# A change to a kernel

A Trainium2 kernel in Tile for eight cores. Each change is traced through the code before it is run; then its result is given, and at the end why.

## The inputs

From the reference program:

~~~python
kernel_name = 'mk_conv_seq_d1_conv_nchw512_aa349c'
_drawn_inputs = setup_float32
def setup_float32(seed: int = 0):
    np.random.seed(seed)
    _w = jnp.asarray
    def _rec_inputs():
        import jax
        import jax.numpy as jnp
        _gk = jax.random.key(0)
        x = -0.000125 + 0.9999 * jax.random.normal(jax.random.fold_in(_gk, 1), (4, 512, 128, 128), jnp.float32)
        return x
    x = _rec_inputs()
    def _L0_conv_setup():
        import jax, jax.numpy as jnp
        import numpy as np
        DIM = 512
        NB = 8
        BS = DIM // NB
        MODES = (64, 33)
        LAM = 0.01
        B, H, W = (4, 128, 128)
        def _complex_linear(zr, zi, wr, wi, br, bi):
            yr = jnp.einsum('bhwni,nij->bhwnj', zr, wr) - jnp.einsum('bhwni,nij->bhwnj', zi, wi) + br
            yi = jnp.einsum('bhwni,nij->bhwnj', zr, wi) + jnp.einsum('bhwni,nij->bhwnj', zi, wr) + bi
            return (yr, yi)
        def _softshrink(y, lam):
            return jnp.sign(y) * jnp.maximum(jnp.abs(y) - lam, 0.0)
        key = jax.random.key(0)
        ks = jax.random.split(key, 10)
        f32 = jnp.float32
        return {'x': jax.random.normal(ks[0], (B, DIM, H, W), dtype=f32), 'w1_real': jax.random.normal(ks[1], (NB, BS, BS), dtype=f32) * 0.02, 'w1_imag': jax.random.normal(ks[2], (NB, BS, BS), dtype=f32) * 0.02, 'b1_real': jax.random.normal(ks[3], (NB, BS), dtype=f32) * 0.02, 'b1_imag': jax.random.normal(ks[4], (NB, BS), dtype=f32) * 0.02, 'w2_real': jax.random.normal(ks[5], (NB, BS, BS), dtype=f32) * 0.02, 'w2_imag': jax.random.normal(ks[6], (NB, BS, BS), dtype=f32) * 0.02, 'b2_real': jax.random.normal(ks[7], (NB, BS), dtype=f32) * 0.02, 'b2_imag': jax.random.normal(ks[8], (NB, BS), dtype=f32) * 0.02, 'fuse_w': jax.random.normal(ks[9], (DIM, DIM), dtype=f32) * 0.02}
    _L0_conv_all = _L0_conv_setup()
    _L0_conv_in = {k: v for k, v in _L0_conv_all.items() if k in ('w1_real', 'w1_imag', 'b1_real', 'b1_imag', 'w2_real', 'w2_imag', 'b2_real', 'b2_imag', 'fuse_w', )}
    del _L0_conv_all
    return {
        "x": x,
        "L0_conv_w1_real": _L0_conv_in["w1_real"],
        "L0_conv_w1_imag": _L0_conv_in["w1_imag"],
        "L0_conv_b1_real": _L0_conv_in["b1_real"],
        "L0_conv_b1_imag": _L0_conv_in["b1_imag"],
        "L0_conv_w2_real": _L0_conv_in["w2_real"],
        "L0_conv_w2_imag": _L0_conv_in["w2_imag"],
        "L0_conv_b2_real": _L0_conv_in["b2_real"],
        "L0_conv_b2_imag": _L0_conv_in["b2_imag"],
        "L0_conv_fuse_w": _L0_conv_in["fuse_w"],
    }
def setup_float32(seed=0):
    import zlib
    import numpy as np
    out = dict(_drawn_inputs(seed))
    spreads = {}
    factors = {'L0_conv_w1_real': 8.0,
     'L0_conv_w1_imag': 8.0,
     'L0_conv_b1_real': 8.0,
     'L0_conv_b1_imag': 8.0,
     'L0_conv_w2_real': 8.0,
     'L0_conv_w2_imag': 8.0,
     'L0_conv_b2_real': 8.0,
     'L0_conv_b2_imag': 8.0}
    for name, (base, spread) in spreads.items():
        noise = np.random.default_rng([zlib.crc32(name.encode()), seed]).standard_normal(out[name].shape)
        drawn = base * np.exp(spread * noise) if base else spread * noise
        out[name] = jnp.asarray(drawn.astype(out[name].dtype))
    for name, factor in factors.items():
        out[name] = (out[name] * factor).astype(out[name].dtype)
    return out
def setup_inputs():
    return {k: jnp.asarray(v).astype(jnp.bfloat16) for k, v in setup_float32(0).items()}
~~~

## The kernel

This version passes the check below.

~~~python
from contextlib import ExitStack
import numpy as np
import ml_dtypes
from concourse import bass, mybir
from concourse.libnrt import PhysicalAddress, get_dma_mask_from_physical, logical_to_physical_core_id
ET = mybir.EngineType
ACT = mybir.ActivationFunctionType
ALU = mybir.AluOpType
BF = mybir.dt.bfloat16
F32 = mybir.dt.float32
GROUP = [list(range(8))]
LAM = 0.01
KW, KH = 33, 64
KWP = 5
def input_shard_spec():
    blk = (("core_a", "core_b", "hbm"), None, None)
    bias = (("core_a", "core_b", "hbm"), None)
    return {
        "L0_conv_w1_real": blk, "L0_conv_w1_imag": blk, "L0_conv_w2_real": blk, "L0_conv_w2_imag": blk,
        "L0_conv_b1_real": bias, "L0_conv_b1_imag": bias, "L0_conv_b2_real": bias, "L0_conv_b2_imag": bias,
    }
def _tables():
    n = np.arange(128)
    s = 1.0 / np.sqrt(128.0)
    th = 2 * np.pi * np.outer(n, np.arange(KH)) / 128
    tw = 2 * np.pi * np.outer(n, np.arange(KW)) / 128
    fh = np.concatenate([np.cos(th), -np.sin(th)], 1) * s
    fh2 = np.concatenate([np.concatenate([fh[p::2], fh[p::2]], 0) for p in (0, 1)], 1)
    fw = np.concatenate([np.cos(tw), np.sin(tw)], 1) * s
    ident = np.eye(128)
    c, i = np.cos(th).T * s, np.sin(th).T * s
    gri = np.concatenate([np.concatenate([c, -i], 0), np.concatenate([i, c], 0)], 1)
    gir = np.concatenate([np.concatenate([-i, c], 0), np.concatenate([c, i], 0)], 1)
    iw = np.zeros((128, 128))
    for kw in range(KW):
        a = (1.0 if kw == 0 else 2.0) * s
        iw[2 * kw] = a * np.cos(tw[:, kw])
        iw[2 * kw + 1] = -a * np.sin(tw[:, kw])
    return np.concatenate([fh2, fw, ident, gri, gir, iw], 1).astype(ml_dtypes.bfloat16)
def _phys(arm, rank):
    return logical_to_physical_core_id(arm.logical - arm.logical % 8 + rank, arm.node_id_4)
def kernel(tc, ins, outs):
    nc = tc.nc
    out = outs[0]
    x = ins["x"]
    tab_d = nc.inline_tensor(_tables(), name="tab")
    pid = nc.partition_id()
    with ExitStack() as es:
        pool = lambda name, bufs, **k: es.enter_context(tc.tile_pool(name=name, bufs=bufs, **k))
        const = pool("const", 1)
        p_t1 = pool("t1", 1)
        p_ck = pool("ck", 2)
        p_ex = pool("ex", 1)
        p_mine = pool("mine", 4)
        ps_a = pool("psa", 4, space=bass.MemoryType.PSUM)
        ps_o = pool("pso", 2, space=bass.MemoryType.PSUM)
        ps_f = pool("psf", 1, space=bass.MemoryType.PSUM)
        tab = const.tile([128, tab_d.shape[1]], BF, name="tabs")
        fh, cw, sw, ident = tab[:, 0:256], tab[:, 256:289], tab[:, 289:322], tab[:, 322:450]
        gri, gir, iw = tab[:, 450:706], tab[:, 706:962], tab[0:80, 962:1090]
        xa = const.tile([128, 32, 2, 128], BF, name="xa")
        xs_t = [const.tile([128, 4, 2048], BF, name=f"xs{i}") for i in range(2)]
        stage = const.tile([128, 2048], BF, name="stage")
        NS = 3
        slots_t = [const.tile([128, 7, 1024], BF, name=f"slots{i}") for i in range(NS)]
        dr_t = [const.tile([128, 8, KWP * KH], BF, name=f"dr{i}") for i in range(2)]
        gd_t = [const.tile([80, 16, 512], BF, name=f"gd{i}") for i in range(2)]
        def load_xa(b, n=1):
            w = 32 // n
            for g in range(n):
                for half in range(2):
                    nc.sync.dma_start(
                        out=xa[64 * half:64 * half + 64, w * g:w * g + w, :, :].rearrange("p c r w -> p c (r w)"),
                        in_=x[b, bass.ds(pid * 64 + 32 * half + w * g, w), :, :].rearrange("c (p r) w -> p c (r w)", r=2))
        def load_xs(b):
            for ct in range(0, 4, 2):
                nc.sync.dma_start(
                    out=xs_t[b % 2][:, ct:ct + 2, :],
                    in_=x[b, 128 * ct:128 * ct + 256, bass.ds(pid * 16, 16), :].rearrange("(t c) h w -> c t (h w)", t=2))
        def piece(kind, b, p, skip0):
            buf = xa if kind == "xa" else xs_t[b % 2]
            if kind == "xa":
                nc.vector.memset(buf[:, 8 * p:8 * p + 8, 0, 0:1], 0.0)
            else:
                nc.vector.memset(buf[:, p, 0:1], 0.0)
            def go(rank):
                if kind == "xa":
                    for half in range(2):
                        c0 = rank * 64 + 32 * half + 8 * p
                        nc.sync.dma_start(
                            out=buf[64 * half:64 * half + 64, 8 * p:8 * p + 8, :, :].rearrange("p c r w -> p c (r w)"),
                            in_=x[b, bass.ds(c0, 8), :, :].rearrange("c (p r) w -> p c (r w)", r=2))
                else:
                    nc.sync.dma_start(
                        out=buf[:, p, :], in_=x[b, 128 * p:128 * p + 128, bass.ds(rank * 16, 16), :].rearrange("c h w -> c (h w)"))
            if skip0:
                for arm in tc.SwitchCoreId([ET.SP], n=128):
                    if arm.logical % 8:
                        go(arm.logical % 8)
            else:
                go(pid)
        feeds = []
        def feed_credit(kind, b):
            f = len(feeds)
            feeds.append((kind, b))
            buf = xa if kind == "xa" else xs_t[b % 2]
            first = 4 if kind == "xa" else 1
            for arm in tc.SwitchCoreId([ET.Pool], n=128):
                if arm.logical % 8 == 0:
                    masks = [get_dma_mask_from_physical(int(arm) % 128, _phys(arm, k)) for k in range(first, first + 4)]
                    total = sum(bin(m).count("1") for m in masks)
                    for i, m in enumerate(masks):
                        pa = PhysicalAddress.from_phys(_phys(arm, first + i), node_id=arm.node_id_4)
                        cc.remote_sem_update(s_fcredit[f], pid=pa.pnc, routing_id=pa.rid, release=[buf[:]] if i == 0 else [],
                                             dma_engine_mask=m, local_sem=l_fcredit)
                    cc.wait_inc(l_fcredit, total, block_collective=True)
        def feed():
            f = len(feeds) - 1
            kind, b = feeds[f]
            buf = xa if kind == "xa" else xs_t[b % 2]
            first = 4 if kind == "xa" else 1
            for arm in tc.SwitchCoreId([ET.Pool, ET.SP], n=128):
                rank = arm.logical % 8
                here, root = int(arm) % 128, _phys(arm, 0)
                q = rank - first
                if rank == 0:
                    total = sum(bin(get_dma_mask_from_physical(_phys(arm, k), here)).count("1") for k in range(first, first + 4))
                    cc.wait_inc(s_feed[f], total, acquire=[buf[:]])
                    continue
                mine = 0 <= q < 4
                if mine:
                    if kind == "xa":
                        for half in range(2):
                            c0 = 32 * half + 8 * q
                            nc.sync.dma_start(
                                out=stage[64 * half:64 * half + 64, :].rearrange("p (c f) -> p c f", c=8),
                                in_=x[b, c0:c0 + 8, :, :].rearrange("c (p r) w -> p c (r w)", r=2))
                    else:
                        nc.sync.dma_start(out=stage[:], in_=x[b, 128 * q:128 * q + 128, 0:16, :].rearrange("c h w -> c (h w)"))
                if mine:
                    mask = get_dma_mask_from_physical(here, root)
                    back = get_dma_mask_from_physical(root, here)
                    cc.wait_inc(s_fcredit[f], bin(back).count("1"), block_collective=True)
                    pa = PhysicalAddress.from_phys(root, node_id=arm.node_id_4)
                    src = stage[:].rearrange("p (c r w) -> p c r w", c=8, r=2) if kind == "xa" else stage[:]
                    dst = buf[:, 8 * q:8 * q + 8, :, :] if kind == "xa" else buf[:, q, :]
                    cc.remote_dma(dst, src, remote_sem=s_feed[f], pid=pa.pnc, routing_id=pa.rid, dma_engine_mask=mask, local_sem=l_feed[f])
        def feed_settle():
            f = len(feeds) - 1
            first = 4 if feeds[f][0] == "xa" else 1
            for arm in tc.SwitchCoreId([ET.Pool], n=128):
                if 0 <= arm.logical % 8 - first < 4:
                    mask = get_dma_mask_from_physical(int(arm) % 128, _phys(arm, 0))
                    cc.wait_inc(l_feed[f], bin(mask).count("1"), acquire_for_writing=[stage[:]], block_collective=True)
        flip = [0]
        def evict(o, i):
            flip[0] ^= 1
            if flip[0]:
                nc.scalar.copy(out=o, in_=i)
            else:
                nc.vector.tensor_copy(o, i)
        es.enter_context(tc.manual_schedule(engines={ET.PE, ET.Activation, ET.DVE, ET.SP, ET.Pool}))
        cc = es.enter_context(tc.collective(
            replica_groups=GROUP, shared_outs=[t[:] for t in slots_t + dr_t + gd_t + xs_t + [xa]], sems=8 * NS + 25))
        left = list(cc.sems)
        take = lambda n: [left.pop(0) for _ in range(n)]
        s_data = [take(7) for _ in range(NS)]
        s_credit, s_x1, s_x2 = take(NS), take(4), take(4)
        l_data, l_x, s_feed, s_fcredit = take(4), take(2), take(3), take(3)
        l_credit, l_fcredit = take(1)[0], take(1)[0]
        l_feed = take(3)
        BL = nc.gpsimd.remote_dma_broadcast_local_sem_inc
        open_x = []
        def settle_x():
            while open_x:
                sem, src = open_x.pop()
                cc.wait_inc(sem, BL, acquire_for_writing=[src], block_collective=True)
        warm = const.tile([128, 1], F32, name="warm")
        nc.vector.memset(warm[:], 0.0)
        nc.scalar.activation(warm[:], warm[:], ACT.Gelu)
        nc.sync.dma_start(out=tab[:, 0:256], in_=tab_d[:, 0:256])
        load_xa(0, 4)
        nc.sync.dma_start(out=tab[:, 256:1090], in_=tab_d[:, 256:1090])
        w1 = const.tile([128, 128], BF, name="w1")
        w2 = const.tile([128, 128], BF, name="w2")
        bb = const.tile([128, 2], BF, name="bb")
        for w, r, i in ((w1, "L0_conv_w1_real", "L0_conv_w1_imag"), (w2, "L0_conv_w2_real", "L0_conv_w2_imag")):
            nc.gpsimd.dma_start(out=w[0:64, 0:64], in_=ins[r][0, :, :])
            nc.gpsimd.dma_start(out=w[64:128, 64:128], in_=ins[r][0, :, :])
            nc.gpsimd.dma_start(out=w[0:64, 64:128], in_=ins[i][0, :, :])
            nc.gpsimd.dma_start(out=w[64:128, 0:64], in_=ins[i][0, :, :])
        for col, r, i in ((0, "L0_conv_b1_real", "L0_conv_b1_imag"), (1, "L0_conv_b2_real", "L0_conv_b2_imag")):
            nc.gpsimd.dma_start(out=bb[0:64, col:col + 1], in_=ins[r][0, :].unsqueeze(1))
            nc.gpsimd.dma_start(out=bb[64:128, col:col + 1], in_=ins[i][0, :].unsqueeze(1))
        fwt = [p_mine.tile([128, 2, 512], BF, name="mine") for _ in range(2)]
        for t in range(2):
            nc.sync.dma_start(out=fwt[t][:], in_=ins["L0_conv_fuse_w"][256 * t:256 * t + 256, :].rearrange("(t p) c -> p t c", p=128))
        dd = const.tile([128, 8 * KWP, KH], BF, name="dd")
        nc.gpsimd.memset(dd[:], 0.0)
        b1 = const.tile([128, 1], F32, name="b1")
        b2p = const.tile([128, 1], F32, name="b2p")
        b2m = const.tile([128, 1], F32, name="b2m")
        wt = const.tile([128, 4, 512], BF, name="wt")
        wn = const.tile([128, 2, 4, 512], BF, name="wn")
        def prep_small():
            for w in (w1, w2):
                nc.vector.tensor_scalar(out=w[64:128, 0:64], in0=w[64:128, 0:64], scalar1=-1.0, scalar2=None, op0=ALU.mult)
            nc.vector.tensor_copy(b1[:], bb[:, 0:1])
            nc.vector.tensor_scalar(out=b2p[:], in0=bb[:, 1:2], scalar1=-LAM, scalar2=None, op0=ALU.add)
            nc.vector.tensor_scalar(out=b2m[:], in0=bb[:, 1:2], scalar1=LAM, scalar2=None, op0=ALU.add)
        def prep_fuse(ct):
            sl = slice(128 * ct, 128 * ct + 128)
            ps = ps_a.tile([128, 512], F32, name="ps")
            for ot in range(4):
                o = slice(128 * ot, 128 * ot + 128)
                nc.tensor.matmul(ps[:, o], lhsT=fwt[ot // 2][:, ot % 2, sl], rhs=ident, start=True, stop=True)
            nc.scalar.copy(out=wn[:, 0, ct, :], in_=ps[:])
            nc.vector.tensor_copy(wt[:, ct, :], ps[:])
            nc.vector.tensor_tensor(out=wt[:, ct, sl], in0=ps[:, sl], in1=ident, op=ALU.add)
            if ct % 2:
                two = slice(ct - 1, ct + 1)
                nc.sync.dma_start(out=wn[64:128, 1, two, :], in_=wn[0:64, 0, two, :])
                nc.sync.dma_start(out=wn[0:64, 1, two, :], in_=wn[64:128, 0, two, :])
        def s1(b):
            t1 = p_t1.tile([128, KH, 3, 64], BF, name="t1")
            def neg(q):
                nc.vector.tensor_scalar(out=t1[:, :, 2, 8 * q:8 * q + 8], in0=t1[:, :, 0, 8 * q:8 * q + 8], scalar1=-1.0, scalar2=None, op0=ALU.mult)
                nc.vector.tensor_scalar(out=t1[:, :, 2, 32 + 8 * q:40 + 8 * q], in0=t1[:, :, 0, 32 + 8 * q:40 + 8 * q], scalar1=-1.0, scalar2=None, op0=ALU.mult)
            def step(g):
                pa = [ps_a.tile([128, 4, 2, KH], F32, name="ps") for _ in range(2)]
                for j in range(4):
                    for r in range(2):
                        for half in range(2):
                            p = slice(64 * half, 64 * half + 64)
                            nc.tensor.matmul(pa[half][:, j, :, :], lhsT=xa[p, 4 * g + j, r, :], rhs=fh[p, 128 * r:128 * r + 128], start=r == 0, stop=r == 1)
                for half in range(2):
                    c = slice(32 * half + 4 * g, 32 * half + 4 * g + 4)
                    evict(t1[:, :, 0:2, c].rearrange("w k r c -> w r k c"), pa[half][:].rearrange("w c r k -> w r k c"))
                if g % 2:
                    neg(g // 2)
            return t1, [lambda g=g: step(g) for g in range(8)]
        def s2_mlp(b, t1):
            zs, hs = {}, {}
            def s2(g):
                ps = ps_a.tile([128, 8, KW], F32, name="ps")
                z = p_ck.tile([128, 8, KW], BF, name="z", bufs=4)
                for j in range(8):
                    kh = 8 * g + j
                    nc.tensor.matmul(ps[:, j, :], lhsT=t1[:, kh, 0:2, :], rhs=cw, start=True, stop=False)
                    nc.tensor.matmul(ps[:, j, :], lhsT=t1[:, kh, 1:3, :], rhs=sw, start=False, stop=True)
                nc.scalar.copy(out=z[:], in_=ps[:])
                zs[g] = z
            def l1(g):
                ps = ps_a.tile([128, 8, KW], F32, name="ps")
                h = p_ck.tile([128, 8, KW], BF, name="h", bufs=2)
                nc.tensor.matmul(ps[:], lhsT=w1[:], rhs=zs[g][:], start=True, stop=True)
                nc.scalar.activation(h[:], ps[:], ACT.Gelu, bias=b1[:], scale=1.0)
                hs[g] = h
            def l2(g):
                h = hs.pop(g)
                ps = ps_a.tile([128, 8, KW], F32, name="ps")
                r1 = p_ck.tile([128, 8, KW], BF, name="r1", bufs=2)
                r2 = p_ck.tile([128, 8, KW], BF, name="r2", bufs=3)
                nc.tensor.matmul(ps[:], lhsT=w2[:], rhs=h[:], start=True, stop=True)
                nc.scalar.activation(r1[:], ps[:], ACT.Relu, bias=b2p[:], scale=1.0)
                nc.vector.tensor_scalar(out=r2[:], in0=ps[:], scalar1=b2m[:], scalar2=0.0, op0=ALU.add, op1=ALU.min)
                hs["r", g] = r1, r2
            def diff(g):
                r1, r2 = hs["r", g]
                nc.vector.tensor_tensor(out=r2[:], in0=r2[:], in1=zs.pop(g)[:], op=ALU.subtract)
            def total(g):
                r1, r2 = hs.pop(("r", g))
                nc.vector.tensor_tensor(out=dd[:, 0:KW, 8 * g:8 * g + 8].rearrange("c w h -> c h w"), in0=r1[:], in1=r2[:], op=ALU.add)
            def step(i):
                if i < 8:
                    s2(i)
                if 0 <= i - 1 < 8:
                    l1(i - 1)
                if 0 <= i - 2 < 8:
                    l2(i - 2)
                if 0 <= i - 3 < 8:
                    total(i - 3)
                if 0 <= i - 2 < 8:
                    diff(i - 2)
                if i == 9:
                    total(7)
            return [lambda i=i: step(i) for i in range(10)]
        def exchange1(b):
            dr = dr_t[b % 2]
            settle_x()
            inc = cc.remote_dma_broadcast_einops(
                dr[:], dd[:].rearrange("p (s k) h -> p s (k h)", s=8), remote_sem=s_x1[b], rearrange="R p S f -> S p R f", local_sem=l_x[0])
            open_x.append((l_x[0], dd[:]))
            cc.wait_inc(s_x1[b], inc, acquire=[dr[:]])
        def fuse(b):
            st = {}
            def fstep(k):
                dr = dr_t[b % 2]
                if k == 0:
                    st["gs"] = p_ex.tile([128, KWP * 2, 512], BF, name="gs")
                two = k + 1 < KWP
                px = ps_f.tile([128, 512], F32, name="px")
                py = ps_f.tile([128, 512], F32, name="py")
                lo, hi = slice(0, 64), slice(64, 128)
                for R in range(8):
                    s0, s1_ = slice(k * KH, k * KH + KH), slice((k + 1) * KH, (k + 2) * KH)
                    f = dict(start=R == 0, stop=R == 7)
                    nc.tensor.matmul(px[lo, :], lhsT=dr[lo, R, s0], rhs=wn[lo, R % 2, R // 2, :], **f)
                    nc.tensor.matmul(py[hi, :], lhsT=dr[hi, R, s0], rhs=wn[hi, 1 - R % 2, R // 2, :], **f)
                    if two:
                        nc.tensor.matmul(px[hi, :], lhsT=dr[lo, R, s1_], rhs=wn[lo, R % 2, R // 2, :], **f)
                        nc.tensor.matmul(py[lo, :], lhsT=dr[hi, R, s1_], rhs=wn[hi, 1 - R % 2, R // 2, :], **f)
                f0 = p_ck.tile([128, 512], BF, name="f0")
                nc.scalar.copy(out=f0[lo, :], in_=px[lo, :])
                nc.vector.tensor_copy(f0[hi, :], py[hi, :])
                st[k] = (f0, gri)
                if two:
                    f1 = p_ck.tile([128, 512], BF, name="f1")
                    nc.scalar.copy(out=f1[lo, :], in_=py[lo, :])
                    nc.vector.tensor_copy(f1[hi, :], px[hi, :])
                    st[k + 1] = (f1, gir)
            def gstep(k):
                f, tb = st[k]
                for ri in range(2):
                    ps = ps_a.tile([128, 512], F32, name="ps")
                    nc.tensor.matmul(ps[:], lhsT=tb[:, 128 * ri:128 * ri + 128], rhs=f[:], start=True, stop=True)
                    evict(st["gs"][:, 2 * k + ri, :], ps[:])
            def send():
                gd = gd_t[b % 2]
                settle_x()
                inc = cc.remote_dma_broadcast_einops(
                    gd[:], st["gs"][:], remote_sem=s_x2[b], rearrange="R (S a) j o -> S (R j) a o", local_sem=l_x[1])
                open_x.append((l_x[1], st["gs"][:]))
                cc.wait_inc(s_x2[b], inc, acquire=[gd[:]])
            F = lambda k: (lambda: fstep(k))
            G = lambda *ks: (lambda: [gstep(k) for k in ks])
            return [F(0), F(2), G(0, 1), F(4), G(2, 3), G(4), send]
        def emit(b):
            st = {}
            def dense(i):
                ot, ch = i // 4, i % 4
                o = slice(128 * ot, 128 * ot + 128)
                ps = ps_o.tile([128, 512], F32, name="po")
                for ct in range(4):
                    nc.tensor.matmul(ps[:], lhsT=wt[:, ct, o], rhs=xs_t[b % 2][:, ct, 512 * ch:512 * ch + 512], start=ct == 0, stop=False)
                st[i] = ps
            def fin(i):
                ot, ch = i // 4, i % 4
                o = slice(128 * ot, 128 * ot + 128)
                gd = gd_t[b % 2]
                if ch % 2 == 0:
                    st["m"] = p_mine.tile([128, 1024], BF, name="mine")
                mine = st["m"]
                ps = st.pop(i)
                for r in range(4):
                    nc.tensor.matmul(ps[:, 128 * r:128 * r + 128], lhsT=gd[:, 4 * ch + r, o], rhs=iw, start=False, stop=r == 3)
                evict(mine[:, 512 * (ch % 2):512 * (ch % 2) + 512], ps[:])
                if ch % 2:
                    gather(b, ot, ch // 2, mine)
            def step(i):
                if i + 1 < 16:
                    dense(i + 1)
                fin(i)
            return [lambda: dense(0)] + [lambda i=i: step(i) for i in range(16)]
        turn = [0]
        LAG = 2
        mines = []
        def gather(b, ot, hf, mine):
            n = turn[0]
            turn[0] += 1
            mines.append(mine)
            slots, data, credit = slots_t[n % NS], s_data[n % NS], s_credit[n % NS]
            for arm in tc.SwitchCoreId([ET.Pool, ET.SP], n=128):
                rank = arm.logical % 8
                here, root = int(arm) % 128, _phys(arm, 0)
                if rank == 0:
                    masks = [get_dma_mask_from_physical(here, _phys(arm, k)) for k in range(1, 8)]
                    if n >= NS:
                        if n > NS:
                            cc.wait_inc(l_credit, sum(bin(m).count("1") for m in masks), block_collective=True)
                        for k in range(1, 8):
                            pa = PhysicalAddress.from_phys(_phys(arm, k), node_id=arm.node_id_4)
                            cc.remote_sem_update(credit, pid=pa.pnc, routing_id=pa.rid, release=[slots[:]] if k == 1 else [],
                                                 dma_engine_mask=masks[k - 1], local_sem=l_credit)
                        if n == 31:
                            cc.wait_inc(l_credit, sum(bin(m).count("1") for m in masks), block_collective=True)
                    for k in range(1, 8):
                        got = bin(get_dma_mask_from_physical(_phys(arm, k), here)).count("1")
                        cc.wait_inc(data[k - 1], got, acquire=[slots[:, k - 1, :]])
                    for k in range(8):
                        h0 = 16 * k + 8 * hf
                        nc.sync.dma_start(
                            out=out[b, 128 * ot:128 * ot + 128, h0:h0 + 8, :].rearrange("c h w -> c (h w)"),
                            in_=mine[:] if k == 0 else slots[:, k - 1, :])
                else:
                    mask = get_dma_mask_from_physical(here, root)
                    if n >= NS:
                        back = get_dma_mask_from_physical(root, here)
                        cc.wait_inc(credit, bin(back).count("1"), block_collective=True)
                    if n >= LAG:
                        cc.wait_inc(l_data[(n - LAG) % 4], bin(mask).count("1"), acquire_for_writing=[mines[n - LAG][:]], block_collective=True)
                    pa = PhysicalAddress.from_phys(root, node_id=arm.node_id_4)
                    cc.remote_dma(slots[:, rank - 1, :], mine[:], remote_sem=data[rank - 1], pid=pa.pnc, routing_id=pa.rid, dma_engine_mask=mask,
                                  local_sem=l_data[n % 4])
                    if n == 31:
                        for m in (n - 1, n):
                            cc.wait_inc(l_data[m % 4], bin(mask).count("1"), acquire_for_writing=[mines[m][:]], block_collective=True)
        run = lambda fs: [f() for f in fs]
        def merge(*lists):
            at = sorted((((i + 0.5) / len(l), n, i) for n, l in enumerate(lists) for i in range(len(l))))
            return [lists[n][i] for _, n, i in at]
        def pieces(kind, b, skip0):
            return [lambda p=p: piece(kind, b, p, skip0) for p in range(4)]
        t1, st = s1(0)
        run(st)
        prep_small()
        load_xa(1)
        load_xs(0)
        mid = s2_mlp(0, t1)
        run(mid[0:4])
        for ct, f in enumerate(mid[4:8]):
            f()
            prep_fuse(ct)
        run(mid[8:])
        exchange1(0)
        run(pieces("xs", 1, False))
        t1, st = s1(1)
        run(st[0:3])
        run(fuse(0))
        run(st[3:])
        run(pieces("xa", 2, False))
        e = emit(0)
        e[0]()
        e = e[1:]
        for b in range(4):
            if b < 3:
                mid = s2_mlp(b + 1, t1)
                run(mid[0:3])
                ld = pieces("xs", b + 1, True) if b > 0 else []
                run(merge(e[0:6], mid[3:], ld))
                exchange1(b + 1)
                if b > 0:
                    feed_settle()
                    feed_credit("xs", b + 1)
                if b < 2:
                    t1, st = s1(b + 2)
                    run(merge(e[6:9], st))
                else:
                    run(e[6:9])
                if b > 0:
                    feed()
                ld = pieces("xa", 3, True) if b == 0 else []
                run(merge(e[9:13], fuse(b + 1), ld))
                if b == 0:
                    feed_credit("xa", 3)
                run(e[13:14])
                if b == 0:
                    feed()
                run(e[14:15])
                e1 = emit(b + 1)
                e1[0]()
                run(e[15:])
                e = e1[1:]
            else:
                run(e)
        feed_settle()
        settle_x()
~~~

## The check

Each version is built for the chip and then run in the instruction-level simulator with its race detector on. The run must end, and the outputs must be finite and agree with the reference within bounds. A version can fail by a data race, a semaphore race, a deadlock, NaN or inf, wrong values, a read of memory that it has not written, or a refusal by the build. The simulator fills memory that was never written with NaN and refuses most reads of bytes that still belong to an earlier tile. Tile gives a tile its slot at its first write; tiles of one tag take their slots in the order in which the code first writes them, while other ready work may be reordered; a deadlock over slots is found when the kernel is built. The race detector takes semaphore waits and drains, with what follows from them, as order. Queue order serves between TensorE's matmuls and transposes, except in the row-tile case below; on another engine it does not order a compute instruction's write after an earlier compute instruction's read, whatever the distance. It also counts as data races, when nothing orders them, two engines on one PSUM bank and 32-partition quadrant, reads included; two matmuls from different row tiles of one tiling mode into one bank and quadrant; and two Pool instructions in which different Q7 cores both read or both write the same 16 partitions, the cores being counted from each operand's start partition. A wait on an engine's compute instruction covers its earlier compute instructions. Most reads of SBUF or PSUM bytes last written under another tensor's name are refused, padding included.

## Change 1, to the kernel above

~~~diff
--- before.py
+++ after.py
@@ -34,8 +34,8 @@
     iw = np.zeros((128, 128))
     for kw in range(KW):
         a = (1.0 if kw == 0 else 2.0) * s
-        iw[2 * kw] = a * np.cos(tw[:, kw])
-        iw[2 * kw + 1] = -a * np.sin(tw[:, kw])
+        iw[10 + 2 * kw] = a * np.cos(tw[:, kw])
+        iw[11 + 2 * kw] = -a * np.sin(tw[:, kw])
     return np.concatenate([fh2, fw, ident, gri, gir, iw], 1).astype(ml_dtypes.bfloat16)
 def _phys(arm, rank):
     return logical_to_physical_core_id(arm.logical - arm.logical % 8 + rank, arm.node_id_4)
@@ -197,6 +197,8 @@
             nc.sync.dma_start(out=fwt[t][:], in_=ins["L0_conv_fuse_w"][256 * t:256 * t + 256, :].rearrange("(t p) c -> p t c", p=128))
         dd = const.tile([128, 8 * KWP, KH], BF, name="dd")
         nc.gpsimd.memset(dd[:], 0.0)
+        for g in gd_t:
+            nc.gpsimd.memset(g[0:16, :, :], 0.0)
         b1 = const.tile([128, 1], F32, name="b1")
         b2p = const.tile([128, 1], F32, name="b2p")
         b2m = const.tile([128, 1], F32, name="b2m")
@@ -270,7 +272,7 @@
                 nc.vector.tensor_tensor(out=r2[:], in0=r2[:], in1=zs.pop(g)[:], op=ALU.subtract)
             def total(g):
                 r1, r2 = hs.pop(("r", g))
-                nc.vector.tensor_tensor(out=dd[:, 0:KW, 8 * g:8 * g + 8].rearrange("c w h -> c h w"), in0=r1[:], in1=r2[:], op=ALU.add)
+                nc.vector.tensor_tensor(out=dd[:, KWP:KWP + KW, 8 * g:8 * g + 8].rearrange("c w h -> c h w"), in0=r1[:], in1=r2[:], op=ALU.add)
             def step(i):
                 if i < 8:
                     s2(i)
@@ -328,10 +330,12 @@
             def send():
                 gd = gd_t[b % 2]
                 settle_x()
-                inc = cc.remote_dma_broadcast_einops(
-                    gd[:], st["gs"][:], remote_sem=s_x2[b], rearrange="R (S a) j o -> S (R j) a o", local_sem=l_x[1])
-                open_x.append((l_x[1], st["gs"][:]))
-                cc.wait_inc(s_x2[b], inc, acquire=[gd[:]])
+                for arm in tc.SwitchCoreId([ET.Pool], n=128):
+                    if arm.logical % 8:
+                        cc.remote_dma_broadcast_einops(
+                            gd[:], st["gs"][:], remote_sem=s_x2[b], rearrange="R (S a) j o -> S (R j) a o", local_sem=l_x[1])
+                        cc.wait_inc(l_x[1], BL, acquire_for_writing=[st["gs"][:]], block_collective=True)
+                cc.wait_inc(s_x2[b], 14, acquire=[gd[:]])
             F = lambda k: (lambda: fstep(k))
             G = lambda *ks: (lambda: [gstep(k) for k in ks])
             return [F(0), F(2), G(0, 1), F(4), G(2, 3), G(4), send]
~~~

### Trace

1. Hunks in order.
- `_tables`: rows of `iw` move from `2 * kw` to `10 + 2 * kw`, inside the same `np.zeros((128, 128))`.
- Setup: two Pool memsets of `g[0:16, :, :]` for `gd_t[0]` and `gd_t[1]`, placed after the `dd` memset.
- `total`: DVE writes `dd[:, 5:38, ...]` instead of `dd[:, 0:33, ...]`.
- `send`: ranks 1 to 7 broadcast and then wait on `l_x[1]` at once. Rank 0 sends nothing. Every core waits 14 on `s_x2[b]`, and the `open_x` entry for `gs` is gone.

2. Do the new indices stay in range? `kw=0` gives rows 10 and 11, `kw=16` gives 42 and 43, and `kw=32` gives 74 and 75. The operand is `iw = tab[0:80, 962:1090]`, so 75 fits. `dd` has `8 * KWP` = 40 columns, and 5:38 fits. Columns 0..4 and 38..39 keep the zeros of `nc.gpsimd.memset(dd[:], 0.0)`. No later write touches them, for any `b`.

3. Does the frequency still meet its table row? Exchange 1 splits `dd` as `(s k)` with k = 5, so rank s receives columns 5s..5s+4, which is kw = 5(s-1)+k.
- Rank 0 receives five zero columns.
- Rank 1 receives kw 0..4, rank 4 receives 15..19, and rank 7 receives 30..34, the last two being zero columns.

`gs` index j = 2k+ri, and the destination is `(R j)`, row 10R+2k+ri = 10+2kw+ri. That equals the new `iw` row. For rank 7, kw 33 and 34 land on rows 76..79, where `iw` is zero and the data are finite zeros. The numbers agree.

4. Rows 0..9 of `gd` no longer come from a sender, so who writes them? `fin` reads `gd[:, 4 * ch + r, o]` over 80 partitions. The memset covers 0..15 under the same tensor, both buffers, whole free extent. With b = 0, 2 on `gd_t[0]` and 1, 3 on `gd_t[1]`, rows 0..9 are never written again, so they stay zero. The PE read follows `acquire=[gd[:]]` on Pool, a wait on a Pool instruction later than the memsets, which covers them. No NaN meets the zero rows of `iw`.

5. Are the memset operands legal? They are SBUF, bf16, start partition 0, 16 partitions. By the Trainium skill's GPSIMD page, core k owns partitions 16k..16k+15, so only core 0 writes here, and the two memsets hit different tensors. `dd` is another tensor too. No two cores write the same group.

6. The memset also covers rows 10..15, which rank 1 writes remotely. Could rank 1's first broadcast meet a receiver's memset? For `gd_t[0]`, rank 1 reaches `send` for b = 0 only after `cc.wait_inc(s_x1[0], inc, acquire=[dr[:]])`, which needs the receiver's own exchange-1 broadcast. That broadcast stands on the receiver's Pool after both memsets. It must wait for DVE `total(7)`, which is far later in the program, but the semaphore chain through `dd` names the `dd` memset, one instruction before the `gd` memsets.

7. So the order rests on Pool running a memset before a later broadcast that Pool issues. The Trainium skill's GPSIMD page warns that consecutive Pool instructions are no barrier between different cores. Here the memset is wholly core 0's work, and that page says each core starts the next instruction after finishing its share. SWDGE descriptors come from a pair of Q7 cores; the DMA page's pipeline drawing names cores 0-1. On that reading the broadcast follows core 0's memset, though completion of the memset's last write is not named by any printed wait. This is the weakest edge; the lines deciding what `cc` waits for before a broadcast are not printed. For `gd_t[1]` the edge is firmer: after the memsets Pool executes the `s_x1[0]` acquire, PE waits on it to read `dr`, and exchange 1 of b = 1 carries that on.

8. Is 14 the right count? The original waits `inc` for eight senders, each core included. The value of `inc` is not printed. If each sender adds 2 at each receiver, eight give 16 and seven give 14. The printed lines show nothing against it, and a uniform count per sender fits 14. The semaphore is separate for each b, so no leftover from another batch can meet the wait.

9. Does the lost rank 0 message remove an order? One candidate is `dr_t[0]` on rank 0: read in `fuse(0)`, rewritten by exchange 1 of b = 2. Other ranks can issue that only after `s_x1[1]`, which includes rank 0's broadcast of b = 1. That broadcast reads `dd` written from PSUM by layer-2 matmuls of b = 1, issued on PE after `fuse(0)`. A wait on those covers the earlier matmuls, so the reads are done. `dr_t[1]` closes the same way: `fuse(1)` precedes exchange 1 of b = 2.

10. `gd_t[0]` on rank 0 is read by `emit(0)`, which ends with `run(e[15:])` in iteration 0. Remote writes for b = 2 need `s_x1[2]` from rank 0, whose layer-2 matmuls of b = 2 follow `emit(0)` on PE. `gd_t[1]`: `emit(1)` ends in iteration 1, and b = 3 needs exchange 1 of iteration 2. Both reuses are ordered.

11. Is `gs` safe with one buffer? On ranks 1..7, `cc.wait_inc(l_x[1], BL, acquire_for_writing=[st["gs"][:]], ...)` stands right after the broadcast, before the next `fuse` writes `gs`. On rank 0 no DMA reads it. `l_x[1]` gets one increment set per wait, so two batches cannot mix. `settle_x()` at the head of `send` pops the exchange-1 entry; later calls find an empty list or the next `dd` entry. `dd` is still settled before b + 1 overwrites it.

12. Deadlock: ranks 1..7 wait for their own send, which once issued depends on no wait of rank 0. Rank 0 waits for seven sends, each preceded by `s_x1[b]`, to which rank 0 still contributes. Batches 0, 1, 2 and 3 repeat this with no cycle. A broadcast inside a `SwitchCoreId` arm resembles the `cc.remote_dma` in `gather`; whether the builder accepts this form is not printed.

13. Weighing: indices, zeros, counts and reuse orders agree. The riskiest new access is the memset of rows 10..15 of `gd_t[0]` against rank 1's first broadcast. The line that stands against a race is `cc.wait_inc(s_x1[0], inc, acquire=[dr[:]])`, fed by a Pool broadcast issued after that memset. The forecast is a pass, with a data race there as the main alternative and a refused broadcast in an arm behind it.

Verdict before the run: it passes the check (chance of passing: 62 in 100).

### Result

The version failed with a data race.

~~~text
concourse.bass_interp.WorkerRaceCondition: Worker process crashed during simulation: 1 (exit code 1), 3 (exit code 1), 4 (exit code 1), 5 (exit code 1), 6 (exit code 1), 7 (exit code 1), 8 (exit code 1)
Worker 1 raised bass_rust.RaceCondition: Multi-core race on gd0_135: prior op issued by core 0, current op issued by core 1 (detected on core 0)
WRITE(gd0_135) without proper synchronization with prior op WRITE(gd0_135) which is core 0 Pool instruction #18, but this WRITE is only synchronized with core 0 Pool instructions through #17.
Prior Instruction I-176 :  PL Memset wait:S[DMAHOSTGEN0_88]>=16 out=[dt.bfloat16@gd0_135_set:[[8192, 16], [1, 8192]]] mode=Const constant=0  update:S[Pool_88]++1 layer=timed_kernel
Current Instruction I-860 :  PL RemoteDMABroadcastHostgenTriggerAnt wait:S[monotonic_255]>=R[Pool_monotonic_255_cnt] out=[dt.bfloat16@gd0_135_set:[[8192, 80], [1, 8192]]] in=[dt.bfloat16@gs_718_set:[[5120, 128], [1, 5120]]] contiguous_bytes=1024 remote_sem=129 remote_sem_name=collective_28_88 local_sem_update=SyncUpdate(sync_type='semaphore', id=138, ant_name='collective_37_88', update_mode='sem-add-imm', update_value=16, update_reg=None) src_stride_d=4194304 src_stride_i=262144 src_stride_j=1024 dst_stride_s=2621440 dst_stride_i=1024 dst_stride_j=262144 dim_i=16 dim_j=10 dst_shared=False cce= [cut]
Prior Instruction Traceback:
File "kernel.py", line 201, in kernel
nc.gpsimd.memset(g[0:16, :, :], 0.0)
Current Instruction Traceback:
File "kernel.py", line 433, in kernel
run(fuse(0))
File "kernel.py", line 412, in <lambda>
run = lambda fs: [f() for f in fs]
File "kernel.py", line 335, in send
~~~

## Trying a fix

Step 6 found this edge. Core 0's Pool #18 is the `gd0_135` memset, and core 1's broadcast I-860 is ordered only through #17, the `dd` memset. Both `gd` memsets must precede the `dd` memset, whose completion DVE awaits before exchange 1.

~~~diff
--- before.py
+++ after.py
@@ -197,7 +197,7 @@
             nc.sync.dma_start(out=fwt[t][:], in_=ins["L0_conv_fuse_w"][256 * t:256 * t + 256, :].rearrange("(t p) c -> p t c", p=128))
         dd = const.tile([128, 8 * KWP, KH], BF, name="dd")
-        nc.gpsimd.memset(dd[:], 0.0)
         for g in gd_t:
             nc.gpsimd.memset(g[0:16, :, :], 0.0)
+        nc.gpsimd.memset(dd[:], 0.0)
         b1 = const.tile([128, 1], F32, name="b1")
         b2p = const.tile([128, 1], F32, name="b2p")
~~~

With Pool order kept, the wait of `total` on the `dd` memset covers both `gd` memsets, and each core's exchange-1 broadcast carries that to rank 1 before its first write of rows 10 to 19. Counts and space stay the same. The remaining risk is a later fault hidden by this one, in the broadcast within arms or the count 14; seven senders adding 2 each give exactly 14, so a pass is likely. Chance of passing: 87 in 100.

The patched version passed the check.

The pass confirms that waiting on the `dd` memset covers the two `gd` memsets now before it, and that the broadcasts in arms and the count 14 pass this check; the version was not run on a chip. The patch removes the reported race by a real wait and gives up none of the change. The try's "must" is too strong: clearing only rows 0 to 9, which no sender writes any more, would also leave no overlap with rank 1's rows. Rank 1 still overwrites the cleared rows 10 to 15, now after a completed memset.

## Why change 1 failed

The check takes semaphore waits and drains, with what follows from them, as order; a wait on a Pool compute instruction covers, of Pool's compute instructions, only that one and earlier ones. Before the change no local instruction wrote `gd_t`, and each sender had its own ten rows, so the first remote write needed no such order.

On a chip only the checker objects: the memset is Q7 core 0's work, each core starts its next Pool instruction after finishing its share, and rank 1's write comes only after core 0's later broadcast and a whole fuse stage.

The trace in hindsight. Step 6 already had the gap: the chain "names the `dd` memset, one instruction before the `gd` memsets". Step 7 then let Pool position close it, reasoning from Q7 core 0's sequence, although no wait named the `gd` memset. Step 13 offered `cc.wait_inc(s_x1[0], inc, acquire=[dr[:]])` as protection, but its chain runs through `dd`. The patched version leaves that chain as it is and moves the memsets under it.

Steps 4 and 7 treat `wait_inc` without `block_collective=True` as something Pool executes, and steps 6 and 12 speak of it as a wait at its place in the code. It only declares a count, and later uses of the acquired buffer wait. What steps 6 and 12 draw from it still holds, through the PE reads of `dr` that feed `gs` and the PE reads of `gd`. In step 4 the PE read of rows 0 to 9 is therefore ordered after the memset likely by Tile's own dependency on that local write. Step 7's reason for a firmer edge for `gd_t[1]` falls too; the message does not report that buffer, and the patched version moves its memset as well.

Step 8's 14 is right: each of seven senders adds 2 to every receiver.

To carry over. When a local memset is added to a buffer that other cores write remotely, compare its rows with each sender's destination rows. Where they overlap, shrink the memset to the rows that no sender writes, or find a wait or drain that covers the memset, such as a wait on it or on a later compute instruction of its engine, and that a later broadcast of this core carries to the sender before its write, because a wait reaching only an earlier Pool instruction, or a later place on the Pool queue, is not that order to the checker.
